# A change to a kernel

A Trainium2 kernel in Tile for eight cores. Each change is traced through the code before it is run; then its result is given, and at the end why.

## The inputs

From the reference program:

~~~python
kernel_name = 'mk_flamingo_gated_d1_seqx_r8_1554b9'
~~~

The reference program's inputs, by name, type and shape, before any split over the cores:

~~~text
x: bfloat16 [64, 64, 256]
ctx_2048: bfloat16 [64, 64, 256]
g_xattn: bfloat16 [1]
g_ffn: bfloat16 [1]
L0_ffn_w_router: bfloat16 [256, 16]
L0_ffn_w_gate: bfloat16 [16, 256, 128]
L0_ffn_w_up: bfloat16 [16, 256, 128]
L0_ffn_w_down: bfloat16 [16, 128, 256]
L0_ffn_w_sh_gate: bfloat16 [256, 704]
L0_ffn_w_sh_up: bfloat16 [256, 704]
L0_ffn_w_sh_down: bfloat16 [704, 256]
L0_ffn_w_sh_expert_gate: bfloat16 [256, 1]
~~~

## The kernel

This version passes the check below.

~~~python
import numpy as np
import ml_dtypes
from concourse import mybir
from concourse.libnrt import (
    PhysicalAddress,
    get_dma_mask_from_physical,
)
BF = mybir.dt.bfloat16
F32 = mybir.dt.float32
ACTF = mybir.ActivationFunctionType
ALU = mybir.AluOpType
AX = mybir.AxisListType
ENG = mybir.EngineType
NT = 4
NH = 2
ORDER = """
tm0 bn0 bn1 kt0 sm0 ag0 ag1 kT0@a bn3 sm1 eps0 km0@v kt1 pw1_0 kt3 kT1@a kT3@a bn2 kt2
ap1_0 km3@g kT2@a ag2 ag3 qt0 ap1_1 eps1 qT0@a km1@v qt1 ss0 qT1@a tt0 mxa0 ss1 pw1_1
tgx mxb0 V3 ap1_3 nt0 tgf mxa1 sm3 V0 nm0@a qt3 ts0 mxb1 qT3@a V1 ss3 ex0 ap1_2 km2@g
nt1 qt2 mxa3 tm1 nm1@a tt1 qT2@a mxb3 ts1 av0 ex1 sm2 rc0 nt3 V2 ss2 mu0 nm3@a tm3 mxa2
ad0@g av1 tt3 rc1 ts3 b2_0 tm2 mu1 ex3 tt2 mxb2 ad1@g g2_0 nt2 e2_0 b2_1 av3 pw0 nm2@a
g2_1 rc3 ts2 e2_1 l2_0 pw1 ex2 mu3 ht0 l2_1 ad3@g hc0@v ht1 av2 hc1@v b2_3 lo0 gu0_8 rc2
g2_3 lc0@v mu2 e2_3 ad2@g gu0_0 si0_8 pw3 b2_2 a1_0_8 gu0_6 si0_0 g2_2 l2_3 e2_2 a1_0_0
lo1 gu0_4 pw2 si0_6 lc1@a l2_2 R0_5 R0_1 gu0_7 a1_0_6 si0_4 R0_2 R0_3 a1_0_4 R0_6@g ht2
R0_4 gu0_9 si0_7 R0_8 hc2@v R0_7 a1_0_7 lo2 ht3 si0_9 gu0_10 R0_9 hc3@v lc2@a R0_10
a1_0_9 lo3 gu1_2 R0_11 si0_10 R0_16 lc3@v R0_12 R1_1 R1_5 R0_13 R1_3 a1_0_10 R0_14@g
R1_4 gu1_8 si1_2 R1_8 R1_2 R1_16 R0_15 R1_6@g a1_1_2 gu1_9 si1_8 R0_17 R1_9 R1_7 R1_10
a1_1_8 gu1_1 si1_9 R1_11 R1_12 a1_1_9 cp0 gu1_5 si1_1 R1_13 R1_14@g ct0@a a1_1_1 gu1_3
si1_5 R1_15 R1_17 a1_1_5 gu1_6 si1_3 a1_1_3 gu1_10 si1_6 a1_1_6 gu0_5 si1_10 a1_1_10
gu0_1 si0_5 a2_0_0@g a1_0_5 gu0_2 si0_1 a2_0_4@g a1_0_1 gu1_7 si0_2 a2_0_1@g a1_0_2 cp1
accB0 gu0_3 si1_7 a2_0_6@v a2_0_7@g a2_0_5@v a1_1_7 gu1_0 si0_3 ct1@v a2_0_2@g a2_0_10@v
a2_0_9@v accA dn0_1 si1_0 a1_0_3 dn0_4 a1_1_0 a2_0_3@g dn0_6 a2_0_8@v dn0_0 dn0_9 dn0_5
dn0_7 dn0_10 dn0_8 a2_1_1@v a2_1_0@g dn0_2 dn1_0_1 dn0_3 a2_1_3@v a2_1_2@g dn1_0_0 finA
dn1_0_3 gu1_4 a2_1_7@v a2_1_9@g a2_1_6@v a2_1_10@v dn1_0_7 si1_4 dn1_0_6 a2_1_8@v
a2_1_5@g dn1_0_2 dn1_0_9 a1_1_4 dn1_0_10 dn1_0_8 a2_1_4@g accB1 dn1_1_1 dn1_1_8 dn1_0_5
dn1_1_5 dn1_1_7 dn1_0_4 dn1_1_4 finB0 dn1_1_3 dn1_1_10 dn1_1_9 dn1_1_2 dn1_1_6 dn1_1_0
finB1
"""
def input_shard_spec():
    b = ("core_a", "core_b", "hbm")
    return {"x": (b, None, None), "ctx_2048": (b, None, None)}
def _consts():
    c = np.zeros((128, 404), np.float32)
    c[:, 0:128] = np.eye(128)
    c[:, 128:256] = 200.0 * np.eye(128)
    p = np.arange(128)
    q = p % 64
    k = np.arange(64)
    c[:, 256:320] = np.where(k[None, :] > q[:, None], -200.0, 0.0)
    for j in range(4):
        c[:, 320 + j] = ((p % 64) // 16 == j).astype(np.float32)
    c[:, 324:340] = np.arange(16)[None, :]
    c[:, 340:404] = np.where(q[:, None] > k[None, :], -200.0, 0.0)
    return c.astype(ml_dtypes.bfloat16)
def _selectors():
    c = np.zeros((128, 8, 64), np.float32)
    for r in range(2):
        c[64 * r + np.arange(8), np.arange(8), :] = 1.0
    return c.reshape(128, 512).astype(ml_dtypes.bfloat16)
def kernel(tc, ins, outs):
    nc = tc.nc
    ins = {k: v[tuple(slice(None) for _ in v.shape)] for k, v in ins.items()}
    out = outs[0][:, :, :]
    x = ins["x"].flatten_outer_dims()
    ctx = ins["ctx_2048"].flatten_outer_dims()
    consts = nc.inline_tensor(_consts(), name="attn_consts")
    selectors = nc.inline_tensor(_selectors(), name="attn_selectors")
    from contextlib import ExitStack
    with ExitStack() as es:
        cp = es.enter_context(tc.sbuf_pool(name="const", bufs=1))
        wp = es.enter_context(tc.sbuf_pool(name="work", bufs=4))
        ap_ = es.enter_context(tc.sbuf_pool(name="act", bufs=6))
        a1p = es.enter_context(tc.sbuf_pool(name="act1", bufs=22))
        a2p = es.enter_context(tc.sbuf_pool(name="act2", bufs=22))
        ps_sc = es.enter_context(tc.psum_pool(name="ps_sc", bufs=3))
        ps_w = es.enter_context(tc.psum_pool(name="ps_w", bufs=2))
        land = cp.tile([128, 8, NT, 256], BF, name="land")
        cc = es.enter_context(
            tc.collective(
                replica_groups=[list(range(8))], shared_outs=[land[:]], sems=3
            )
        )
        xt = cp.tile([128, NT, 256], BF, name="xt")
        kt_in = cp.tile([128, NT, 256], BF, name="kt_in")
        cst = cp.tile([128, 404], BF, name="cst")
        xv = x.rearrange("(t p) d -> p t d", p=128)
        cv = ctx.rearrange("(t p) d -> p t d", p=128)
        nc.scalar.dma_start(out=cst[:], in_=consts[:, :])
        nc.sync.dma_start(out=xt[:, 0:2, :], in_=xv[:, 0:2, :])
        nc.sync.dma_start(out=kt_in[:, 0:2, :], in_=cv[:, 0:2, :])
        nc.sync.dma_start(out=xt[:, 2:4, :], in_=xv[:, 2:4, :])
        nc.sync.dma_start(out=kt_in[:, 2:4, :], in_=cv[:, 2:4, :])
        vraw = cp.tile([128, 8, 256], BF, name="vraw")
        cb_v = ctx.rearrange("(b k) d -> k b d", k=64)
        for d in range(2):
            nc.sync.dma_start(out=vraw[64 * d : 64 * d + 64, :, :], in_=cb_v)
        sel = cp.tile([128, 8, 64], BF, name="sel")
        nc.scalar.dma_start(out=sel[:].rearrange("p a k -> p (a k)"), in_=selectors[:, :])
        gx = cp.tile([128, 1], BF, name="gx")
        gf = cp.tile([128, 1], BF, name="gf")
        nc.sync.dma_start(out=gx[:], in_=ins["g_xattn"].unsqueeze(0).to_broadcast([128, 1]))
        nc.sync.dma_start(out=gf[:], in_=ins["g_ffn"].unsqueeze(0).to_broadcast([128, 1]))
        wr = cp.tile([128, 2, 17], BF, name="wr")
        nc.sync.dma_start(
            out=wr[:, :, 0:16],
            in_=ins["L0_ffn_w_router"].rearrange("(p k) e -> p k e", k=2),
        )
        nc.sync.dma_start(
            out=wr[:, :, 16:17],
            in_=ins["L0_ffn_w_sh_expert_gate"].rearrange("(p k) e -> p k e", k=2),
        )
        wg = cp.tile([128, 16, 2, 128], BF, name="wg")
        wu = cp.tile([128, 16, 2, 128], BF, name="wu")
        wd = cp.tile([128, 16, 256], BF, name="wd")
        wsg = cp.tile([128, 2, 768], BF, name="wsg")
        wsu = cp.tile([128, 2, 768], BF, name="wsu")
        wsd = cp.tile([128, 6, 256], BF, name="wsd")
        gv = ins["L0_ffn_w_gate"].rearrange("e (p k) f -> p e k f", k=2)
        uv = ins["L0_ffn_w_up"].rearrange("e (p k) f -> p e k f", k=2)
        dv = ins["L0_ffn_w_down"].rearrange("e f h -> f e h")
        wsdv = ins["L0_ffn_w_sh_down"]
        for c in range(4):
            s = slice(4 * c, 4 * c + 4)
            nc.sync.dma_start(out=wg[:, s], in_=gv[:, s])
            nc.sync.dma_start(out=wu[:, s], in_=uv[:, s])
        nc.sync.dma_start(
            out=wsg[:, :, 0:704],
            in_=ins["L0_ffn_w_sh_gate"].rearrange("(p k) f -> p k f", k=2),
        )
        nc.sync.dma_start(
            out=wsu[:, :, 0:704],
            in_=ins["L0_ffn_w_sh_up"].rearrange("(p k) f -> p k f", k=2),
        )
        for c in range(2):
            s = slice(8 * c, 8 * c + 8)
            nc.sync.dma_start(out=wd[:, s], in_=dv[:, s])
        nc.sync.dma_start(
            out=wsd[:, 0:5, :], in_=wsdv[0:640, :].rearrange("(t p) h -> p t h", p=128)
        )
        nc.sync.dma_start(out=wsd[0:64, 5, :], in_=wsdv[640:704, :])
        ident = cst[:, 0:128]
        ident200 = cst[:, 128:256]
        maskneg = cst[:, 256:320]
        masknegT = cst[:, 340:404]
        zz = cp.tile([128, 512], BF, name="zz")
        nc.vector.memset(zz[:], 0.0)
        mhalf = cp.tile([128, 2], F32, name="mhalf")
        nc.vector.memset(mhalf[:], -0.5)
        warm = cp.tile([128, 2], F32, name="warm")
        nc.scalar.activation(warm[:], mhalf[:], ACTF.Exp)
        vd = cp.tile([128, 8, 8, 2, 17], BF, name="vd")
        nc.gpsimd.memset(vd[:], 0.0)
        for d in range(2):
            ps = slice(64 * d, 64 * d + 64)
            nc.gpsimd.memset(vd[ps, :, :, d, 16:17], 1.0)
        nc.vector.memset(wsg[:, :, 704:768], 0.0)
        nc.vector.memset(wsu[:, :, 704:768], 0.0)
        nc.vector.memset(wsd[64:128, 5, :], 0.0)
        hm32 = cp.tile([128, 4], F32, name="hm32")
        nc.vector.tensor_copy(hm32[:], cst[:, 320:324])
        iota = cp.tile([128, 16], F32, name="iota")
        nc.gpsimd.tensor_copy(iota[:], cst[:, 324:340])
        tgx = cp.tile([128, 1], F32, name="tgx")
        tgf = cp.tile([128, 1], F32, name="tgf")
        x1 = cp.tile([128, NT, 256], F32, name="x1")
        hT = cp.tile([128, NH, 2, 256], BF, name="hT")
        lg = cp.tile([128, NT, 17], F32, name="lg")
        nmxs = [cp.tile([128, 2, 64], BF, name=f"nmx{t}") for t in range(NT)]
        for t in range(NT):
            (nc.vector if t < 2 else nc.gpsimd).memset(nmxs[t][:], 0.0)
        cb = [cp.tile([128, 17, 256], BF, name=f"cb{h}") for h in range(NH)]
        V, P, A = nc.vector, nc.gpsimd, nc.scalar
        step = {}
        T = {}
        def on(*names):
            def reg(f):
                for n in names:
                    step[n] = f
                return f
            return reg
        def copy(eng, dst, src):
            if eng is A:
                A.copy(dst, src)
            else:
                eng.tensor_copy(dst, src)
        def attention(t):
            h, i = t // 2, t % 2
            qsl = [slice(0, 64), slice(64, 128)]
            @on(f"bn{t}")
            def _(e):
                if ("st", h) not in T:
                    T["st", h] = wp.tile([128, 2, 6], F32, name="sta")
                    T["mv", h] = wp.tile([128, 2, 2], F32, name="mva")
                    T["rs", h] = wp.tile([128, 2], F32, name="rsa")
                V.bn_stats(T["st", h][:, i], xt[:, t, :])
            @on(f"ag{t}")
            def _(e):
                V.bn_aggr(T["mv", h][:, i], T["st", h][:, i])
            if i == 1:
                @on(f"eps{h}")
                def _(e):
                    V.tensor_scalar(T["rs", h][:], T["mv", h][:, :, 1], 1e-5, None, ALU.add)
                @on(f"pw1_{h}")
                def _(e):
                    P.tensor_tensor(T["rs", h][:], T["rs", h][:], mhalf[:], ALU.pow)
            @on(f"kt{t}")
            def _(e):
                T["kps", t] = ps_w.tile([128, 2, 128], BF, name="kps", tag="w")
                for g in range(2):
                    nc.tensor.transpose(
                        T["kps", t][:, g, :], kt_in[:, t, 128 * g : 128 * g + 128], ident
                    )
            @on(f"kT{t}")
            def _(e):
                T["kT", t] = wp.tile([128, 2, 128], BF, name="kT")
                copy(e, T["kT", t][:], T["kps", t][:])
            @on(f"km{t}")
            def _(e):
                kT = T["kT", t]
                km = T["km", t] = wp.tile([128, 4, 2, 128], BF, name="km")
                if e is V:
                    for j in range(4):
                        V.tensor_scalar(km[:, j], kT[:], hm32[:, j : j + 1], None, ALU.mult)
                else:
                    e.tensor_tensor(
                        km[:].rearrange("p j g k -> p j (g k)"),
                        kT[:]
                        .rearrange("p g k -> p (g k)")
                        .unsqueeze(1)
                        .to_broadcast([128, 4, 256]),
                        cst[:, 320:324].unsqueeze(2).to_broadcast([128, 4, 256]),
                        ALU.mult,
                    )
            @on(f"ap1_{t}")
            def _(e):
                mv, rs = T["mv", h], T["rs", h]
                T["hn", t] = wp.tile([128, 256], BF, name="hn")
                V.tensor_scalar(
                    T["hn", t][:],
                    xt[:, t, :],
                    mv[:, i, 0:1],
                    rs[:, i : i + 1],
                    ALU.subtract,
                    ALU.mult,
                )
            @on(f"qt{t}")
            def _(e):
                T["qps", t] = ps_w.tile([128, 2, 128], BF, name="qps", tag="w")
                for g in range(2):
                    nc.tensor.transpose(
                        T["qps", t][:, g, :], T["hn", t][:, 128 * g : 128 * g + 128], ident
                    )
            @on(f"qT{t}")
            def _(e):
                T["qT", t] = wp.tile([128, 2, 128], BF, name="qT")
                copy(e, T["qT", t][:], T["qps", t][:])
            def mask(dst, m):
                for c in qsl:
                    for r in range(2):
                        nc.tensor.matmul(
                            dst[c, r],
                            ident200[qsl[r], qsl[r]],
                            m[qsl[r]].unsqueeze(1).to_broadcast([64, 8, 64]),
                            start=True,
                            stop=True,
                            skip_group_check=True,
                        )
            @on(f"sm{t}")
            def _(e):
                T["sc", t] = ps_sc.tile([128, 2, 2, 4, 64], F32, name="sc", tag="sc")
                mask(T["sc", t][:].rearrange("p r a b k -> p r (a b) k"), maskneg)
            @on(f"ss{t}")
            def _(e):
                km, qT, sc = T["km", t], T["qT", t], T["sc", t]
                for g in range(2):
                    for b in range(2):
                        for r in range(2):
                            nc.tensor.matmul(
                                sc[qsl[b], r, g],
                                qT[qsl[r], g, qsl[b]],
                                km[qsl[r], :, g, qsl[b]],
                                start=False,
                                stop=True,
                                skip_group_check=True,
                            )
            def row_max(r):
                V.tensor_reduce(
                    nmxs[t][:, r, 0:8],
                    T["sc", t][:, r].rearrange("p a b k -> p (a b) k"),
                    AX.X,
                    ALU.max,
                    negate=True,
                )
            on(f"mxa{t}")(lambda e: row_max(0))
            on(f"mxb{t}")(lambda e: row_max(1))
            @on(f"nt{t}")
            def _(e):
                T["nps", t] = ps_w.tile([128, 128], BF, name="nps", tag="w")
                nc.tensor.transpose(
                    T["nps", t][:], nmxs[t][:].rearrange("p r a -> p (r a)"), ident
                )
            @on(f"nm{t}")
            def _(e):
                T["nmT", t] = wp.tile([128, 128], BF, name="nmT")
                copy(e, T["nmT", t][:], T["nps", t][:])
            @on(f"tm{t}")
            def _(e):
                T["sct", t] = ps_sc.tile([128, 2, 2, 2, 2, 64], F32, name="sct", tag="sc")
                mask(T["sct", t][:].rearrange("p r g j b q -> p r (g j b) q"), masknegT)
            @on(f"tt{t}")
            def _(e):
                km, qT, sct = T["km", t], T["qT", t], T["sct", t]
                for g in range(2):
                    for b in range(2):
                        for jp in range(2):
                            for d in range(2):
                                for r in range(2):
                                    nc.tensor.matmul(
                                        sct[qsl[d], r, g, jp, b],
                                        km[qsl[r], 2 * jp + d, g, qsl[b]],
                                        qT[qsl[r], g, qsl[b]],
                                        start=False,
                                        stop=True,
                                        skip_group_check=True,
                                    )
            @on(f"ts{t}")
            def _(e):
                nmT, sct = T["nmT", t], T["sct", t]
                for g in range(2):
                    for jp in range(2):
                        for d in range(2):
                            for r in range(2):
                                nc.tensor.matmul(
                                    sct[qsl[d], r, g, jp].rearrange("p b q -> p (b q)"),
                                    sel[qsl[r], 4 * g + 2 * jp + d, :],
                                    nmT[qsl[r], :],
                                    start=False,
                                    stop=True,
                                    skip_group_check=True,
                                )
            @on(f"ex{t}")
            def _(e):
                T["pT", t] = wp.tile([128, 2, 2, 2, 128], BF, name="pT")
                A.activation(
                    T["pT", t][:].rearrange("p r g j q -> p (r g j q)"),
                    T["sct", t][:].rearrange("p r g j b q -> p (r g j b q)"),
                    ACTF.Exp,
                    scale=0.25,
                )
            @on(f"V{t}")
            def _(e):
                bs = slice(2 * t, 2 * t + 2)
                for d in range(2):
                    P.tensor_copy(
                        vd[qsl[d], bs, :, d, 0:16],
                        vraw[qsl[d], bs, :].rearrange(
                            "p b (m d e) -> p b m d e", d=2, e=16
                        )[:, :, :, d, :],
                    )
            @on(f"av{t}")
            def _(e):
                pT = T["pT", t]
                av = T["av", t] = ps_w.tile([128, 16, 17], F32, name="av", tag="w")
                for r in range(2):
                    for g in range(2):
                        for jp in range(2):
                            m = 4 * g + 2 * r + jp
                            for b in range(2):
                                nc.tensor.matmul(
                                    av[qsl[b], 2 * m : 2 * m + 2, :].rearrange(
                                        "p a e -> p (a e)"
                                    ),
                                    pT[:, r, g, jp, qsl[b]],
                                    vd[:, 2 * t + b, m].rearrange("p a e -> p (a e)"),
                                    start=True,
                                    stop=True,
                                )
            @on(f"rc{t}")
            def _(e):
                T["rsum", t] = wp.tile([128, 16], F32, name="rsum")
                V.reciprocal(T["rsum", t][:], T["av", t][:, :, 16])
            @on(f"mu{t}")
            def _(e):
                V.scalar_tensor_tensor(
                    x1[:, t].rearrange("p (h e) -> p h e", e=16),
                    T["av", t][:, :, 0:16],
                    tgx[:, 0:1],
                    T["rsum", t][:].unsqueeze(2).to_broadcast([128, 16, 16]),
                    ALU.mult,
                    ALU.mult,
                )
            @on(f"ad{t}")
            def _(e):
                e.tensor_tensor(x1[:, t], x1[:, t], xt[:, t], ALU.add)
            @on(f"b2_{t}")
            def _(e):
                T["st2", t] = wp.tile([128, 6], F32, name="stb")
                V.bn_stats(T["st2", t][:], x1[:, t])
            @on(f"g2_{t}")
            def _(e):
                T["mv2", t] = wp.tile([128, 2], F32, name="mvb")
                V.bn_aggr(T["mv2", t][:], T["st2", t][:])
            @on(f"e2_{t}")
            def _(e):
                T["rs2", t] = wp.tile([128, 1], F32, name="rsb")
                V.tensor_scalar(T["rs2", t][:], T["mv2", t][:, 1:2], 1e-5, None, ALU.add)
            @on(f"pw{t}")
            def _(e):
                P.tensor_tensor(T["rs2", t][:], T["rs2", t][:], mhalf[:, 0:1], ALU.pow)
            @on(f"l2_{t}")
            def _(e):
                T["h2", t] = wp.tile([128, 256], BF, name="h2")
                V.tensor_scalar(
                    T["h2", t][:],
                    x1[:, t],
                    T["mv2", t][:, 0:1],
                    T["rs2", t][:, 0:1],
                    ALU.subtract,
                    ALU.mult,
                )
            @on(f"ht{t}")
            def _(e):
                T["hps", t] = ps_w.tile([128, 2, 128], BF, name="hps", tag="w")
                h2v = T["h2", t][:].rearrange("p (c k) -> p k c", k=2)
                for k in range(2):
                    nc.tensor.transpose(T["hps", t][:, k, :], h2v[:, k, :], ident)
            tsl = slice(128 * i, 128 * i + 128)
            @on(f"hc{t}")
            def _(e):
                copy(e, hT[:, h, :, tsl], T["hps", t][:])
            @on(f"lo{t}")
            def _(e):
                T["lps", t] = ps_w.tile([128, 17], F32, name="lps", tag="w")
                for k in range(2):
                    nc.tensor.matmul(
                        T["lps", t][:],
                        hT[:, h, k, tsl],
                        wr[:, k, :],
                        start=(k == 0),
                        stop=(k == 1),
                    )
            @on(f"lc{t}")
            def _(e):
                copy(e, lg[:, t], T["lps", t][:])
        on("tgx")(lambda e: A.activation(tgx[:], gx[:], ACTF.Tanh))
        on("tgf")(lambda e: A.activation(tgf[:], gf[:], ACTF.Tanh))
        def routing(h):
            m8 = cp.tile([128, 2, 8], F32, name=f"m8{h}")
            i8 = cp.tile([128, 2, 8], mybir.dt.uint32, name=f"i8{h}")
            i4 = cp.tile([128, 2, 4], F32, name=f"i4{h}")
            w4 = cp.tile([128, 2, 4], F32, name=f"w4{h}")
            wn = cp.tile([128, 2, 4], F32, name=f"wn{h}")
            s4 = cp.tile([128, 2], F32, name=f"s4{h}")
            sg_ = cp.tile([128, 2, 1], F32, name=f"sg{h}")
            oh = cp.tile([128, 2, 4, 16], F32, name=f"oh{h}")
            cmb = cp.tile([128, 2, 17], BF, name=f"cmb{h}")
            cm = cp.tile([128, 2, 16], F32, name=f"cm{h}")
            cT = cp.tile([17, 256], BF, name=f"cT{h}")
            ls = slice(2 * h, 2 * h + 2)
            def max8(e):
                for i in range(2):
                    V.max(m8[:, i], lg[:, 2 * h + i, 0:16])
            def idx8(e):
                for i in range(2):
                    V.max_index(i8[:, i], m8[:, i], lg[:, 2 * h + i, 0:16])
            steps = [
                max8,
                idx8,
                lambda e: V.tensor_tensor(
                    w4[:],
                    m8[:, :, 0:4],
                    m8[:, :, 0:1].to_broadcast([128, 2, 4]),
                    ALU.subtract,
                ),
                lambda e: A.activation(w4[:], w4[:], ACTF.Tanh, scale=0.5),
                lambda e: A.activation(sg_[:], lg[:, ls, 16:17], ACTF.Tanh, scale=0.5),
                lambda e: e.tensor_copy(i4[:], i8[:, :, 0:4]),
                lambda e: V.tensor_tensor(
                    oh[:],
                    iota[:].unsqueeze(1).unsqueeze(1).to_broadcast([128, 2, 4, 16]),
                    i4[:].unsqueeze(3).to_broadcast([128, 2, 4, 16]),
                    ALU.is_equal,
                ),
                lambda e: V.tensor_scalar(wn[:], w4[:], -1.0, 1.0, ALU.mult, ALU.add),
                lambda e: V.reciprocal(wn[:], wn[:]),
                lambda e: V.scalar_tensor_tensor(
                    w4[:], w4[:], 1.0, wn[:], ALU.add, ALU.mult
                ),
                lambda e: V.tensor_reduce(s4[:], w4[:], AX.X, ALU.add),
                lambda e: V.reciprocal(s4[:], s4[:]),
                lambda e: V.tensor_tensor(
                    w4[:], w4[:], s4[:].unsqueeze(2).to_broadcast([128, 2, 4]), ALU.mult
                ),
                lambda e: e.tensor_tensor(
                    oh[:],
                    oh[:],
                    w4[:].unsqueeze(3).to_broadcast([128, 2, 4, 16]),
                    ALU.mult,
                ),
                lambda e: V.tensor_reduce(
                    cm[:], oh[:].rearrange("p i f e -> p i e f"), AX.X, ALU.add
                ),
                lambda e: V.tensor_scalar(
                    cmb[:, :, 16:17], sg_[:], 0.5, 0.5, ALU.mult, ALU.add
                ),
                lambda e: V.tensor_copy(cmb[:, :, 0:16], cm[:]),
            ]
            for n, f in enumerate(steps):
                on(f"R{h}_{n + 1}")(f)
            @on(f"cp{h}")
            def _(e):
                T["cps", h] = ps_w.tile([17, 2, 128], BF, name="cps", tag="w")
                for i in range(2):
                    nc.tensor.transpose(T["cps", h][:, i, :], cmb[:, i, :], ident)
            @on(f"ct{h}")
            def _(e):
                copy(e, cT[:], T["cps", h][:].rearrange("p i q -> p (i q)"))
                cd = nc.dram_tensor(f"comb_dram{h}", [17, 256], BF)
                nc.sync.dma_start(out=cd[:, :], in_=cT[:])
                for e0, e1 in ((0, 4), (4, 10), (10, 17)):
                    nc.sync.dma_start(
                        out=cb[h][:, e0:e1].rearrange("p e q -> p (e q)"),
                        in_=cd[e0:e1, :]
                        .rearrange("e q -> (e q)")
                        .partition_broadcast(128),
                    )
        ob = cp.tile([128, NT, 256], BF, name="ob")
        outv = out.flatten_outer_dims().rearrange("(r t p) d -> p r t d", r=8, p=128)
        groups = []
        for ep in range(8):
            groups.append([(wg[:, e], wu[:, e], wd[:, e, :], e) for e in (2 * ep, 2 * ep + 1)])
        for sp in range(3):
            grp = []
            for s in (2 * sp, 2 * sp + 1):
                fs = slice(128 * s, 128 * s + 128)
                grp.append((wsg[:, :, fs], wsu[:, :, fs], wsd[:, s, :], 16))
            groups.append(grp)
        NG = len(groups)
        def ffn(h, gi):
            grp = groups[gi]
            @on(f"gu{h}_{gi}")
            def _(e):
                gu = T["gu", h, gi] = ps_sc.tile([128, 2, 2, 256], F32, name="gu", tag="sc")
                for w in range(2):
                    for i in range(2):
                        for k in range(2):
                            nc.tensor.matmul(
                                gu[:, w, i],
                                grp[i][w][:, k, :],
                                hT[:, h, k, :],
                                start=(k == 0),
                                stop=(k == 1),
                            )
            @on(f"si{h}_{gi}")
            def _(e):
                T["sg", h, gi] = ap_.tile([128, 2, 256], BF, name="sg")
                A.activation(T["sg", h, gi][:], T["gu", h, gi][:, 0], ACTF.Silu)
            @on(f"a1_{h}_{gi}")
            def _(e):
                T["a1", h, gi] = a1p.tile([128, 2, 256], BF, name="a1")
                V.tensor_tensor(
                    T["a1", h, gi][:], T["gu", h, gi][:, 1], T["sg", h, gi][:], ALU.mult
                )
            @on(f"a2_{h}_{gi}")
            def _(e):
                T["a2", h, gi] = a2p.tile([128, 2, 256], BF, name="a2")
                e0 = grp[0][3]
                if e0 == 16:
                    c_ = cb[h][:, 16:17, :].to_broadcast([128, 2, 256])
                else:
                    c_ = cb[h][:, e0 : e0 + 2, :]
                e.tensor_tensor(T["a2", h, gi][:], T["a1", h, gi][:], c_, ALU.mult)
            def down(acc, qs):
                left[acc] -= 1
                for i in range(2):
                    for n, q in enumerate(qs):
                        nc.tensor.matmul(
                            T[acc][:, n, :],
                            T["a2", h, gi][:, i, 128 * q : 128 * q + 128],
                            grp[i][2],
                            start=(left[acc] == NG - 1 and i == 0 and n == 0),
                            stop=(left[acc] == 0 and i == 1),
                            skip_group_check=True,
                        )
            if h == 0:
                on(f"dn0_{gi}")(lambda e: down("accA", (0, 1)))
            else:
                on(f"dn1_0_{gi}")(lambda e: down("accB0", (0,)))
                on(f"dn1_1_{gi}")(lambda e: down("accB1", (1,)))
        left = {}
        def accumulator(acc, t0, n):
            left[acc] = NG
            @on(acc)
            def _(e):
                T[acc] = ps_w.tile([128, n, 256], F32, name=acc, tag="w")
            @on("fin" + acc[3:])
            def _(e):
                V.scalar_tensor_tensor(
                    ob[:, t0 : t0 + n, :],
                    T[acc][:],
                    tgf[:, 0:1],
                    x1[:, t0 : t0 + n, :],
                    ALU.mult,
                    ALU.add,
                )
        for t in range(NT):
            attention(t)
        for h in range(NH):
            routing(h)
            for gi in range(NG):
                ffn(h, gi)
        accumulator("accA", 0, 2)
        accumulator("accB0", 2, 1)
        accumulator("accB1", 3, 1)
        def send(idx, t0, n):
            ts = slice(t0, t0 + n)
            for arm in tc.SwitchCoreId([ENG.Pool, ENG.SP]):
                rank = arm.logical % 8
                base = arm.logical - rank
                if rank != 0:
                    ph = logical_to_phys(base, arm.node_id_4)
                    pa = PhysicalAddress.from_phys(ph, node_id=arm.node_id_4)
                    cc.remote_dma(
                        land[:, rank, ts, :],
                        ob[:, ts, :],
                        remote_sem=cc.sems[idx],
                        pid=pa.pnc,
                        routing_id=pa.rid,
                        dma_engine_mask=get_dma_mask_from_physical(arm.pa.phys, ph),
                    )
                else:
                    if idx == 0:
                        cc.wait_entry_barrier(synchronizes=[land[:]])
                    total = 0
                    for r in range(1, 8):
                        ps = logical_to_phys(base + r, arm.node_id_4)
                        total += bin(
                            get_dma_mask_from_physical(ps, arm.pa.phys)
                        ).count("1")
                    nc.sync.dma_start(out=outv[:, 0, ts, :], in_=ob[:, ts, :])
                    cc.wait_inc(cc.sems[idx], total, acquire=[land[:, :, ts, :]])
                    if n == 1:
                        nc.sync.dma_start(
                            out=outv[:, 1:8, t0, :], in_=land[:, 1:8, t0, :]
                        )
                    else:
                        for t in range(t0, t0 + n):
                            nc.sync.dma_start(
                                out=outv[:, 1:8, t, :], in_=land[:, 1:8, t, :]
                            )
        engines = {"a": A, "v": V, "g": P}
        with tc.manual_schedule(
            engines={ENG.PE, ENG.Activation, ENG.DVE, ENG.Pool}
        ):
            dm = ps_w.tile([128, 512], F32, name="dm", tag="w")
            for _ in range(6):
                nc.tensor.matmul(dm[:], zz[:, 0:128], zz[:], start=True, stop=True)
            for word in ORDER.split():
                name, _, eng = word.partition("@")
                step[name](engines.get(eng))
        send(0, 0, 2)
        send(1, 2, 1)
        send(2, 3, 1)
def logical_to_phys(lg, node):
    from concourse.libnrt import logical_to_physical_core_id
    return logical_to_physical_core_id(lg, node, trn_type="TRN2")
~~~

## The check

Each version is built for the chip and then run in the instruction-level simulator with its race detector on. The run must end, and the outputs must be finite and agree with the reference within bounds. A version can fail by a data race, a semaphore race, a deadlock, NaN or inf, wrong values, a read of memory that it has not written, or a refusal by the build. The simulator fills memory that was never written with NaN and refuses most reads of bytes that still belong to an earlier tile. Tile gives a tile its slot at its first write; tiles of one tag take their slots in the order in which the code first writes them, while other ready work may be reordered; a deadlock over slots is found when the kernel is built.

## Change 1, to the kernel above

~~~diff
--- before.py
+++ after.py
@@ -406,7 +406,7 @@
                 V.tensor_scalar(T["rs2", t][:], T["mv2", t][:, 1:2], 1e-5, None, ALU.add)
             @on(f"pw{t}")
             def _(e):
-                P.tensor_tensor(T["rs2", t][:], T["rs2", t][:], mhalf[:, 0:1], ALU.pow)
+                P.tensor_scalar(T["rs2", t][:], T["mv2", t][:, 1:2], 1e-5, -0.5, ALU.add, ALU.pow)
             @on(f"l2_{t}")
             def _(e):
                 T["h2", t] = wp.tile([128, 256], BF, name="h2")
~~~

### Trace

1. The diff has one hunk, in step `pw{t}`. The Pool instruction changes from a `tensor_tensor` over `T["rs2", t]` and `mhalf[:, 0:1]` with `ALU.pow` to a `tensor_scalar` over `T["mv2", t][:, 1:2]` with immediates 1e-5 and -0.5 and ops `ALU.add`, `ALU.pow`. It still writes `T["rs2", t]`, fp32 [128, 1]. The tiles touched are `stb`'s product `mvb` and `rsb`, both in `wp`. No PSUM bank, semaphore, pool or ORDER word is altered.

2. Is the new source written before the read? `g2_{t}` holds `V.bn_aggr(T["mv2", t][:], T["st2", t][:])`, which fills [128, 2]; column 1 is the variance, the column `e2_{t}` already takes. ORDER gives "g2_0 nt2 e2_0 b2_1 av3 pw0" for the first trip. For t=1 it gives "g2_1 rc3 ts2 e2_1 l2_0 pw1". For t=3 it gives "g2_3 lc0@v mu2 e2_3 ad2@g gu0_0 si0_8 pw3". For t=2 it gives "g2_2 l2_3 e2_2 a1_0_0 lo1 gu0_4 pw2". In every trip the key `("mv2", t)` exists in `T` and its bytes are written by a traced instruction ahead of the Pool read.

3. What orders VectorE's write of `mv2` with the Pool read, and is the order true at completion? Tile records read-after-write per tile access and generates the semaphores; the instruction is traced inside `tc.manual_schedule`, which fixes engine order, and the unchanged `pw` already needed a Vector-to-Pool wait on `e2`. The new instruction reads `mv2` (writer `bn_aggr`) and overwrites `rs2` (writer `e2`), so it has one true dependency and one write-after-write dependency, both on VectorE. `e2` follows `g2` on that engine, so a wait that covers the later tick covers the earlier. No untracked access is made: both operands are plain tile views.

4. `e2_{t}` remains: `V.tensor_scalar(T["rs2", t][:], T["mv2", t][:, 1:2], 1e-5, None, ALU.add)`. Does its value reach a reader, or land after the Pool result? No instruction reads it any more; it is a dead write. Had it landed after the Pool write, `l2` would scale by var+eps. The write-after-write edge of step 3 puts the Pool instruction after it, and ORDER never puts `e2_{t}` after `pw{t}`. The dead store therefore costs time only.

5. Does the reader get the right value? `l2_{t}` reads `T["rs2", t][:, 0:1]` as its second scalar. ORDER has "pw0 nm2@a g2_1 rc3 ts2 e2_1 l2_0", then "pw1 ex2 mu3 ht0 l2_1", then "pw3 b2_2 a1_0_8 gu0_6 si0_0 g2_2 l2_3", and "pw2 si0_6 lc1@a l2_2". Each follows its `pw`. Arithmetic: op0 gives var + 1e-5, op1 raises to -0.5, so the result is (var+eps)^-0.5. Before, `e2` made var + 1e-5 and Pool raised it to `mhalf` = -0.5. Intermediate and output are fp32, so the results agree to rounding. Adding epsilon twice would need the input to be `rs2`; it is `mv2`, so epsilon enters once. The variance is not negative, so the base is positive and no NaN arises.

6. Slots: `wp` has bufs=4. `mvb` and `rsb` are each allocated for t = 0..3, four tiles in four slots, so no slot is handed on. `mvb` is also read later by `l2` as `T["mv2", t][:, 0:1]`, so its lifetime does not grow. No new wait for a slot and no cycle: the Pool still waits on VectorE at the same place in ORDER.

7. Operand legality: both tensors lie in SBUF, so GpSimd's lack of a PSUM port is not met. Input and output are fp32 [128, 1]; `mv2[:, 1:2]` starts at byte 4, a multiple of the element size. The scalars are immediates. Pow on Pool already runs as `tensor_tensor` in `pw1_{h}`. Whether Pool's `tensor_scalar` takes add followed by pow is a point on which the Trainium skill does not say; this cannot be closed by a line, and it is the remaining doubt.

8. Pool neighbours: the preceding Pool work is `ad`, `V` and `km` steps, on `x1`, `vd` and `km`. The instruction reads nothing another Pool core wrote just before, since `mv2` is written by VectorE's `bn_aggr`. `mhalf` keeps its other reader in `pw1_{h}` and in the warm-up activation.

9. Weighing: no fault is traced on any schedule. The riskiest new access is the Pool read of `mv2[:, 1:2]`, closed by `V.bn_aggr(T["mv2", t][:], T["st2", t][:])` and the tracked dependency on it. The one open place is a build refusal of the Pool operation pair, which no printed line supports. The forecast is that the version passes.

Verdict before the run: it passes the check (chance of passing: 84 in 100).

### Result

The version was refused by the build.

~~~text
AssertionError: tensor_scalar on nc.gpsimd: op0=add and op1=pow must each be one of bypass, add, subtract, mult, max, min, is_equal, is_gt, is_ge, is_le, is_lt, the Pool engine's TENSOR_SCALAR op set (neuron-cc: NCC_IXCG966 "Instruction engine check failed (Pool)"; a bit-vector op pair is a Vector-engine-only form there, NCC_IBIR766). not_equal and the bit-vector ops run on nc.vector.tensor_scalar; divide, pow, mod and abs_max on neither engine's tensor_scalar
~~~

## Trying a fix

The message says that `tensor_scalar` on `nc.gpsimd` got `op0=add` and `op1=pow`, and that each must come from a list that holds `add` but not `pow`; it adds that `pow` runs on neither engine's `tensor_scalar`. The changed line in `pw{t}` passes exactly `ALU.add, ALU.pow`, so tracing the first such step, `pw0`, is enough. Step 7 left this pair open. The old line took `pow` through `tensor_tensor` with `mhalf`, as `pw1_{h}` still does. A repair can keep Pool reading `mv2` directly and adding 1e-5 itself, but raise the sum to -0.5 by `tensor_tensor`. Moving the step to VectorE would not help. No other printed `tensor_scalar` uses `pow`, and `km{t}`, `ap1_{t}`, `l2_{t}` and the routing steps issue theirs on VectorE.

~~~diff
--- before.py
+++ after.py
@@ -407,5 +407,6 @@
             @on(f"pw{t}")
             def _(e):
-                P.tensor_scalar(T["rs2", t][:], T["mv2", t][:, 1:2], 1e-5, -0.5, ALU.add, ALU.pow)
+                P.tensor_scalar(T["rs2", t][:], T["mv2", t][:, 1:2], 1e-5, None, ALU.add)
+                P.tensor_tensor(T["rs2", t][:], T["rs2", t][:], mhalf[:, 0:1], ALU.pow)
             @on(f"l2_{t}")
             def _(e):
~~~

Pool's `tensor_scalar` now carries only `add`, which the message lists, and `pow` returns to the form that the passing kernel used. The result is (var + 1e-5)^-0.5, with epsilon entering once. The new risk is a Pool write of `rs2` read by the next Pool instruction: Tile tracks it, and both cover the same partitions. `e2_{t}` still writes first, ordered by the tracked overwrite. No tile, slot or semaphore total changes, so a pass is very likely. Chance of passing: 95 in 100.

The patched version passed the check.

The run confirms that Pool takes `add` alone in `tensor_scalar` and `pow` in `tensor_tensor`; the patched version was not run on a chip. The patch cures the fault for the check and still computes from `mv2` on Pool. It gives up the single fused instruction. The arithmetic in `e2_{t}` stays a dead store; only its `wp.tile` call is still needed, and no run tested dropping the store.

## Why change 1 failed

By the message, each op of a Pool `tensor_scalar` has to be in that instruction's own set, and the set is tested op by op when the build traces the instruction. Before the change the exponent came from the tile `mhalf` through `tensor_tensor`, and VectorE's `e2_{t}` supplied the epsilon add, so no `tensor_scalar` carried the power.

On a chip. The build refuses this version, so no program exists and nothing reaches a chip.

The trace in hindsight. Step 7 stood at the fault and did not settle it: it wrote "Pow on Pool already runs as `tensor_tensor` in `pw1_{h}`" and left the `tensor_scalar` pair open. Step 9 is the false step: it named the Pool read of `mv2[:, 1:2]` as the riskiest access and forecast a pass over the open pair, which was what failed. That an op runs in `tensor_tensor` says nothing of `tensor_scalar`.

The printed code gave a hint. In the kernel before the change both pow steps take the exponent from a tile, filled by `nc.vector.memset(mhalf[:], -0.5)`, and `eps{h}` and `e2_{t}` spend a separate VectorE `tensor_scalar` on the add. One fused instruction would have been shorter, so the two-instruction form pointed to a limit. The hint is not proof; the op set itself is stated only in the message. The patched version needs two instructions as well, both on Pool, beside the dead store that stays in `e2_{t}`.

Step 8 is incomplete: its list of earlier Pool work leaves out `pw1_{h}`, the earlier `pw{t}` steps and the Pool memsets and copy of the setup. The omission does not bear on the refusal. Steps 2, 4 and 5 hold on the order and the arithmetic, which the refusal did not turn on.

To carry over. When a change moves an ALU op from `tensor_tensor` to `tensor_scalar` on the Pool engine, check both ops against that instruction's own op set; by the message, pow runs in neither Pool's nor VectorE's `tensor_scalar`, though the passing kernel uses pow in `tensor_tensor` on Pool.
